# A change to a kernel

A Trainium2 kernel in raw Bass. Each change is traced through the code before it is run; then its result is given, and at the end why.

## The inputs

From the reference program:

~~~python
kernel_name = 'mk_seq_postln_d1_jaxref_r8_1ad984'
_drawn_inputs = setup_inputs
def setup_inputs(seed: int=0):
    np.random.seed(seed)
    _w = jnp.asarray
    def _L0_attn_setup():
        import jax, jax.numpy as jnp
        import numpy as np
        D_MODEL = 256
        N_HEADS = 32
        N_KV_HEADS = 8
        HEAD_DIM = D_MODEL // N_HEADS
        ROPE_BASE = 10000.0
        def _rope_cos_sin(seq_len, dtype):
            inv_freq = 1.0 / ROPE_BASE ** (jnp.arange(0, HEAD_DIM, 2, dtype=jnp.float32) / HEAD_DIM)
            t = jnp.arange(seq_len, dtype=jnp.float32)
            freqs = jnp.einsum('i,j->ij', t, inv_freq)
            emb = jnp.concatenate([freqs, freqs], axis=-1)
            return (jnp.cos(emb).astype(dtype), jnp.sin(emb).astype(dtype))
        def _rotate_half(x):
            x1, x2 = (x[..., :HEAD_DIM // 2], x[..., HEAD_DIM // 2:])
            return jnp.concatenate([-x2, x1], axis=-1)
        key = jax.random.key(seed)
        ks = jax.random.split(key, 5)
        B, S = (1, 256)
        x = jax.random.normal(ks[0], (B, S, D_MODEL), dtype=jnp.float32)
        sc = 1.0 / np.sqrt(D_MODEL)
        Wq = jax.random.normal(ks[1], (D_MODEL, D_MODEL), dtype=jnp.float32) * sc
        Wk = jax.random.normal(ks[2], (N_KV_HEADS * HEAD_DIM, D_MODEL), dtype=jnp.float32) * sc
        Wv = jax.random.normal(ks[3], (N_KV_HEADS * HEAD_DIM, D_MODEL), dtype=jnp.float32) * sc
        Wo = jax.random.normal(ks[4], (D_MODEL, D_MODEL), dtype=jnp.float32) * sc
        return {'x': x, 'Wq': Wq, 'Wk': Wk, 'Wv': Wv, 'Wo': Wo}
    _L0_attn_in = _L0_attn_setup()
    def _L0_ffn_setup():
        import jax, jax.numpy as jnp
        import numpy as np
        def _sparsify_2to4(h):
            B, S, I = h.shape
            g = h.reshape(B, S, I // 4, 4)
            a = jnp.abs(g)
            _, idx = jax.lax.top_k(a, 2)
            pos = jnp.arange(4)
            mask = (pos == idx[..., 0:1]) | (pos == idx[..., 1:2])
            return (g * mask.astype(g.dtype)).reshape(B, S, I)
        key = jax.random.key(seed)
        k1, k2, k3, k4 = jax.random.split(key, 4)
        B, S, H, I = (4, 256, 256, 1024)
        x = jax.random.normal(k1, (B, S, H), dtype=jnp.float32)
        w_gate = jax.random.normal(k2, (H, I), dtype=jnp.float32) / np.sqrt(H)
        w_up = jax.random.normal(k3, (H, I), dtype=jnp.float32) / np.sqrt(H)
        w_down = jax.random.normal(k4, (I, H), dtype=jnp.float32) / np.sqrt(I)
        return {'x': x, 'w_gate': w_gate, 'w_up': w_up, 'w_down': w_down}
    _L0_ffn_in = _L0_ffn_setup()
    _d = {'L0_attn_x': _L0_attn_in['x'], 'L0_attn_Wq': _L0_attn_in['Wq'], 'L0_attn_Wk': _L0_attn_in['Wk'], 'L0_attn_Wv': _L0_attn_in['Wv'], 'L0_attn_Wo': _L0_attn_in['Wo'], 'L0_ffn_w_gate': _L0_ffn_in['w_gate'], 'L0_ffn_w_up': _L0_ffn_in['w_up'], 'L0_ffn_w_down': _L0_ffn_in['w_down']}
    _x0 = _d['L0_attn_x']
    _d['L0_attn_x'] = jax.random.normal(jax.random.fold_in(jax.random.key(seed), 1), (8, 512, 256), dtype=_x0.dtype)
    del _x0
    return _d
def setup_inputs(seed=0):
    import zlib
    import numpy as np
    out = dict(_drawn_inputs(seed))
    spreads = {}
    factors = {}
    for name, (base, spread) in spreads.items():
        noise = np.random.default_rng([zlib.crc32(name.encode()), seed]).standard_normal(out[name].shape)
        drawn = base * np.exp(spread * noise) if base else spread * noise
        out[name] = jnp.asarray(drawn.astype(out[name].dtype))
    for name, factor in factors.items():
        out[name] = (out[name] * factor).astype(out[name].dtype)
    return out
~~~

## The kernel

This version passes the check below. Parts that the changes do not touch are left out, as marked.

~~~python
from contextlib import ExitStack
import numpy as np
import concourse.bass as bass
from concourse import mybir
F32 = mybir.dt.float32
BF16 = mybir.dt.bfloat16
ALU = mybir.AluOpType
ACT = mybir.ActivationFunctionType
AX = mybir.AxisListType
P = 128
B, S, D = 8, 512, 256
H, KV, HD = 32, 8, 8
I = 1024
TT = S // P
KC = D // P
QK = (H + KV) * HD
QKV = QK + KV * HD
GROUPS = H // 4
SLOTS = H
PARTS = 3
AUG = 96
# ... lines 22 to 24 left out
HALF = S // 2
WINDOW = (19, 3)
WO_AT, GU_AT, DN_AT = 0, 5, 17
# ... lines 28 to 37 left out
PT_ORDER = [(0, 0), (1, 0), (2, 0), (0, 2), (1, 2), (2, 2), (0, 1), (1, 1), (2, 1)]
LAG = {"A": 1, "M": 1, "B": 0, "F": -1}
ROPE_CHUNKS = ((0, P), (P, P), (2 * P, 32), (2 * P + 32, 32))
# ... lines 41 to 46 left out
class Batch:
    def __init__(self, first, r=None, stride=2):
        self.first, self.r, self.stride = first, r, stride
    def plus(self, n):
        return Batch(self.first + n, self.r, self.stride)
    @property
    def real(self):
        return self.r is not None or 0 <= self.first < B
    @property
    def parity(self):
        return self.first % 2
    def count(self, per, more):
        v = self.first * per + more
        return max(v, 0) if self.r is None else v + self.r * (self.stride * per)
    @property
    def index(self):
        return self.count(1, 0)
def mb_count(step, name):
    n = 0
    for stage in "AMBF":
        per = sum(1 for _, _, s in MB_USES if s == stage)
        b = step.plus(LAG[stage])
        n = n + (b.count(per, 0) if step.r is not None else per * min(max(b.first, 0), B))
    here = 0
    for _, use, stage in MB_USES:
        if step.plus(LAG[stage]).real:
            here += 1
        if use == name:
            return n + here
    raise KeyError(name)
class Unit:
    def __init__(self, batch, half):
        self.batch, self.half = batch, half
    @property
    def real(self):
        return self.batch.real
    def count(self, per, more):
        return self.batch.count(2 * per, per * self.half + more)
def units(step, slot):
    last, this = step.plus(-1), step
    for unit, at in ((Unit(last, 0), slot + SLOTS - WINDOW[0]), (Unit(last, 1), slot - WINDOW[1]),
                     (Unit(this, 0), slot - WINDOW[0])):
        if unit.real:
            yield unit, at
def ma_bank(name):
    return {"wo": 1, "dn": 0}[name] if name in ("wo", "dn") else (int(name[2:]) + 1) % 2
def ma_count(unit, name):
    at = {"wo": 0, "dn": 11}[name] if name in ("wo", "dn") else 2 + int(name[2:])
    v = unit.count(10, at)
    return v if unit.batch.r is not None else min(max(v, 1), 20 * B)
def ma_free(unit, name):
    v = ma_count(unit, name) - 2
    return v if unit.batch.r is not None else max(v, 0)
def steps(eng):
# ... lines 101 to 107 left out
def layer_kernel(nc, x, xT, wqkv, wo, wg, wu, wd, ident, cos, sin, out):
    nc.disable_value_cache = True
    with ExitStack() as ctx:
        def sb(name, shape, dt=F32):
            return ctx.enter_context(nc.sbuf_tensor(name, shape, dt))
        def ps(name, shape, dt=F32):
            return ctx.enter_context(nc.psum_tensor(name, shape, dt))
        def sem(name):
            return ctx.enter_context(nc.semaphore(name))
        wqkv_sb = sb("wqkv_sb", [P, KC, QKV])
# ... lines 118 to 121 left out
        id_f = sb("id_f", [P, P])
        id_b = sb("id_b", [P, P], BF16)
        cos_sb = sb("cos_sb", [P, TT, HD])
        sin_sb = sb("sin_sb", [P, TT, HD])
        half_neg = sb("half_neg", [P, 2])
# ... lines 127 to 133 stand in the diff
        k_stack = [sb(f"k_stack{n}", [P, KV, S], BF16) for n in range(2)]
        v_aug = [sb(f"v_aug{n}", [P, TT, KV, 32]) for n in range(2)]
        row_max = sb("row_max", [P, 2, 2, H // 2])
        max_rest = sb("max_rest", [P, 2, H // 2])
        neg_part = sb("neg_part", [P, 2, PARTS, H // 2], BF16)
# ... lines 139 to 143 left out
        feat_T = sb("feat_T", [P, KC, HALF])
# ... lines 145 to 149 left out
        gate = sb("gate", [P, 2, 256])
        hid = sb("hid", [P, 8, HALF])
        mag = sb("mag", [P, 4, 256])
        beats = sb("beats", [P, 6, 256], BF16)
        wins = sb("wins", [P, 4, 256], BF16)
        ps_m = ps("ps_m", [P, 2, 512])
        ps_s = ps("ps_s", [P, 2, 512])
        ps_o = ps("ps_o", [P, 512])
# ... lines 158 to 174 stand in the diff
        aug_in = [sem("aug_in0"), sem("aug_in1")]
        st_ready = sem("st_ready")
        exp_done = sem("exp_done")
        pv_done = sem("pv_done")
        oT_copied = sem("oT_copied")
        recip_made = sem("recip_made")
        summed = [sem("summed1"), sem("summed2")]
        stat_made = [sem("stat_made1"), sem("stat_made2")]
        var_made = [sem("var_made1"), sem("var_made2")]
        rstd_made = [sem("rstd_made1"), sem("rstd_made2")]
        ln_done = [sem("ln_done1"), sem("ln_done2")]
        tanh_done = sem("tanh_done")
        gate_made = sem("gate_made")
        mag_made = sem("mag_made")
        compared = sem("compared")
        wins_made = sem("wins_made")
        sparse_made = sem("sparse_made")
        rot_step = sem("rot_step")
        neg_step = sem("neg_step")
        wins_step = sem("wins_step")
        v_zeroed = sem("v_zeroed")
# ... lines 196 to 201 stand in the diff
            sp.dma_start(xT_sb[:], xT[0]).then_inc(xT_in, 16)
            for dst, src in ((id_f, ident), (cos_sb, cos), (sin_sb, sin)):
# ... lines 204 to 220 stand in the diff
                if store:
                    sp.wait_ge(ln_done[1], unit.count(2, 2))
                    sp.dma_start(dram, xr[:, sl, :]).then_inc(out_done, 16)
                else:
                    sp.wait_ge(out_done, unit.count(16, -16))
                    sp.dma_start(xr[:, sl, :], dram).then_inc(x_in, 16)
            def move_maxima(step, b, q):
                sp.wait_ge(mb_read, mb_count(step, f"mt{q}"))
                hf, hh = q // 2, q % 2
                sp.dma_start(q_stack[b.parity][AUG:AUG + 3, 16 * hh:16 * hh + 16, HALF * hf:HALF * hf + HALF],
                             neg_T[:, q % 2, :]).then_inc(aug_in[q % 2], 16)
            for step in steps(sp):
                bA, bM, bB, bF = (step.plus(LAG[s]) for s in "AMBF")
                if bF.real:
                    move_x(Unit(bF, 1), False)
                if bA.plus(1).real:
                    sp.wait_ge(mb_filled, mb_count(step, "qkv3"))
                    sp.dma_start(xT_sb[:], xT[bA.plus(1).index]).then_inc(xT_in, 16)
                if bB.real:
# ... lines 240 to 258 stand in the diff
                    move_x(Unit(bF, 1), True)
                if bM.real:
                    move_maxima(step, bM, 0)
            sp.wait_ge(out_done, 32 * B)
        @block.tensor
        def _(pe):
            pe.wait_ge(early_in, 16 * 4)
# ... lines 266 to 274 stand in the diff
            def key_scores(step, slot, i):
                b = step.plus(LAG["B"])
                g, pair, kt, hf = key_tile(slot, i)
                n = 4 * slot + i
                head = 4 * g + 2 * pair
# ... lines 280 to 287 stand in the diff
                if quad == 0:
                    pe.wait_ge(v_built, b.count(1, 1))
                if quad % 4 == 0:
                    pe.wait_ge(oT_copied, b.count(8, quad // 4))
                pe.wait_ge(exp_done, b.count(128, 4 * quad + 4))
                for i in range(4):
                    g, pair, kt, hf = key_tile(quad, i)
                    mm = nc.tensor.matmul(ps_o[32 * i:32 * i + 32, :], v_aug[b.parity][:, kt, g, :],
# ... lines 296 to 302 stand in the diff
                    for t in range(2):
                        for h in range(2):
                            mm = nc.tensor.transpose(mb[:, (2 * t + h) * P:(2 * t + h + 1) * P],
                                                     oT_sb[:, (2 * h + t) * P:(2 * h + t + 1) * P], id_f[:])
                elif name.startswith("oT"):
                    half = int(name[2:])
                    pe.wait_ge(mb_read, mb_count(step, "ott7" if half else "ott3"))
                    for kc in range(KC):
                        for t in range(2):
                            mm = nc.tensor.transpose(mb[:, (2 * kc + t) * P:(2 * kc + t + 1) * P],
                                                     o_sb[:, t, kc * P:(kc + 1) * P], id_f[:])
                elif name.startswith("xT"):
                    half = int(name[2:])
                    pe.wait_ge(ln_done[0], Unit(b, half).count(2, 2))
                    for kc in range(KC):
                        for t in range(2):
                            mm = nc.tensor.transpose(mb[:, (2 * kc + t) * P:(2 * kc + t + 1) * P],
                                                     xr[:, 2 * half + t, kc * P:(kc + 1) * P], id_f[:])
                elif name.startswith("qkv"):
# ... lines 322 to 333 stand in the diff
                        for tt in range(TT):
                            mm = nc.tensor.transpose(mb_b[0:w, k * S + tt * P:k * S + (tt + 1) * P],
                                                     part[:, i, tt, c * P:c * P + w], id_b[:])
                else:
                    q = int(name[2:])
                    pe.wait_ge(neg_made, b.count(4, q + 1))
                    pe.sem_inc(passed, 1)
                    for qt in range(2):
                        mm = nc.tensor.transpose(mb_b[0:PARTS * H // 2, qt * P:(qt + 1) * P],
                                                 neg_part[:, qt, :, :].rearrange("p a h -> p (a h)"), id_b[:])
                mm.then_inc(mb_filled, 1)
            def project(step, unit, i):
                t, kc = i // 2, i % 2
                if i == 0:
                    pe.wait_ge(weights_in, 16 * 4)
                    pe.wait_ge(ma_read, ma_free(unit, "wo"))
                    pe.wait_ge(mb_read, mb_count(step, f"oT{unit.half}"))
                mm = nc.tensor.matmul(ma[:, ma_bank("wo"), t * D:(t + 1) * D], feat_T[:, kc, t * P:(t + 1) * P],
                                      wo_sb[:, kc, :], start=(kc == 0), stop=(kc == KC - 1))
                if i == 3:
                    mm.then_inc(ma_filled, 1)
            def gate_up(step, unit, f, i):
                kc = i % 2
                if i == 0:
                    pe.wait_ge(ma_read, ma_free(unit, f"gu{f}"))
                if f == 0 and i == 0:
                    pe.wait_ge(mb_read, mb_count(step, f"xT{unit.half}"))
                mm = nc.tensor.matmul(ma[:, ma_bank(f"gu{f}"), (i // 2) * HALF:(i // 2 + 1) * HALF],
                                      (wg_sb, wu_sb)[i // 2][:, kc, f, :],
                                      feat_T[:, kc, :], start=(kc == 0), stop=(kc == KC - 1))
# ... lines 364 to 373 stand in the diff
                    mm.then_inc(ma_filled, 1)
            for step in steps(pe):
                bM, bB = step.plus(LAG["M"]), step.plus(LAG["B"])
                for slot in range(SLOTS):
                    for i in range(4):
                        if bB.real:
# ... lines 380 to 391 left out
                        for at, name, stage in MB_USES:
                            b = step.plus(LAG[stage])
                            if at == (slot, i) and b.real:
                                side_mb(step, name, b)
                    if bB.real and slot >= 1:
                        values(step, slot - 1)
                if bB.real:
# ... lines 399 to 407 stand in the diff
                if i == 0:
                    act.wait_ge(pv_done, b.count(32, slot - 1))
                act.wait_ge(st_ready, b.count(128, n + 1))
                nc.scalar.activation(prob[:, n % 8, :], ps_s[:, n % 2, :], ACT.Exp, scale=SCALE).then_inc(exp_done, 1)
            def output_copy(b, g, last_use):
                act.wait_ge(pv_done, b.count(32, 4 * g + 4))
                if last_use is not None:
                    act.wait_ge(mb_filled, last_use)
                nc.scalar.copy(oT_sb[:], ps_o[:]).then_inc(oT_copied, 1)
            def side(step, slot, i):
                for at, name, stage in MB_USES:
                    b = step.plus(LAG[stage])
                    if at != (slot, i) or not b.real or name.startswith("ott"):
                        continue
                    act.wait_ge(mb_filled, mb_count(step, name))
                    if name.startswith("qkv"):
                        tt = int(name[3:])
# ... lines 425 to 437 stand in the diff
                            cp = nc.scalar.copy(part_T[0:w, 2 * u:2 * u + len(chunks), :],
                                                mb_b[0:w, 0:len(chunks) * S].rearrange("p (k t) -> p k t", t=S))
                            cp.then_inc(mb_read, 1)
                        else:
                            nc.scalar.copy(part_T[0:P, 2 * u, :], mb_b[0:P, 0:S])
                            nc.scalar.copy(part_T[0:KV * HD, 2 * u + 1, :], mb_b[0:KV * HD, S:2 * S]).then_inc(mb_read, 1)
                    elif name.startswith("mt"):
# ... lines 445 to 447 left out
                        nc.scalar.copy(neg_T[:, q % 2, :], mb_b[0:n, 0:HALF]).then_inc(mb_read, 1)
                    else:
                        unit = Unit(b, int(name[2:]))
                        if name.startswith("xT"):
                            act.wait_ge(ma_filled, ma_count(unit, "wo"))
                        else:
                            act.wait_ge(ma_filled, ma_count(unit, "gu0") - 3 if unit.batch.r is not None else
                                        max(ma_count(unit, "gu0") - 3, 0))
                        nc.scalar.copy(feat_T[:].rearrange("p k t -> p (k t)"), mb[:, :]).then_inc(mb_read, 1)
            for step in steps(act):
                bB, bF = step.plus(LAG["B"]), step.plus(LAG["F"])
                for slot in range(SLOTS):
                    if slot == 1 and bF.real:
                        output_copy(bF, 7, mb_count(step.plus(-1), "ott6"))
                    if slot % 4 == 1 and slot >= 5 and bB.real:
                        g = slot // 4 - 1
                        prev = f"ott{g - 1}" if g else "ott7"
                        output_copy(bB, g, mb_count(step, prev) if g or bF.real else None)
                    for i in range(4):
                        if bB.real:
                            exps(step, slot, i)
                        for unit, at in units(step, slot):
                            if i == 0 and GU_AT < at <= GU_AT + 8:
                                f = at - GU_AT - 1
                                act.wait_ge(ma_filled, ma_count(unit, f"gu{f}"))
                                nc.scalar.activation(gate[:, f % 2, :], ma[:, ma_bank(f"gu{f}"), 0:HALF], ACT.Tanh,
                                                     scale=0.5).then_inc(tanh_done, 1)
                            if i == 3 and at in MAG_AT:
                                t = MAG_AT.index(at)
                                act.wait_ge(ma_read, ma_count(unit, f"gu{4 * t + 3}"))
                                act.wait_ge(compared, unit.count(2, t))
                                nc.scalar.activation(mag[:], hid[:, 4 * t:4 * t + 4, :], ACT.Abs).then_inc(mag_made, 1)
                        side(step, slot, i)
# ... lines 481 to 491 stand in the diff
                head, qt = max_tile(n)
                q = n // 32
                if n % 32 == 0:
                    dve.wait_ge(neg_made, b.count(4, q - 1))
# ... lines 496 to 498 left out
            def normalise_group(step, b, name):
                g = int(name[3:])
                dve.wait_ge(mb_filled, mb_count(step, name))
                t = mb[:, :].rearrange("p (t i c) -> p t i c", t=2, i=8)
                nc.vector.reciprocal(recip[:], t[:, :, :, HD]).then_inc(recip_made, 1)
                dve.wait_ge(recip_made, b.count(8, g + 1))
                o = o_sb[:, :, 64 * (g % 4):64 * (g % 4) + 64].rearrange("p t (i d) -> p t i d", i=8)
                nc.vector.tensor_tensor(o, t[:, :, :, 0:HD], recip[:].unsqueeze(3).broadcast_to([P, 2, 8, HD]),
                                        ALU.mult).then_inc(mb_read, 1)
            def residual(unit, norm, name):
                dve.wait_ge(ma_filled, ma_count(unit, name))
                first = 2 * unit.half
                sl = xr[:, first:first + 2, :]
                nc.vector.tensor_tensor(sl, ma[:, ma_bank(name), :].rearrange("p (k d) -> p k d", k=2), sl,
                                        ALU.add).then_inc(ma_read, 1)
                dve.wait_ge(ma_read, ma_count(unit, name))
                for k in range(2):
                    nc.vector.bn_stats(stats[:, first + k, :], xr[:, first + k, :]).then_inc(summed[norm], 1)
                    dve.wait_ge(summed[norm], unit.count(2, k + 1))
                    dve.sem_inc(passed, 1)
                    nc.vector.bn_aggr(mv[:, first + k, :], stats[:, first + k, :]).then_inc(stat_made[norm], 1)
            def normalise(unit, norm):
                dve.wait_ge(rstd_made[norm], unit.count(1, 1))
                for tt in (2 * unit.half, 2 * unit.half + 1):
                    nc.vector.tensor_scalar(xr[:, tt, :], xr[:, tt, :], mv[:, tt, 0:1], rstd[:, tt:tt + 1],
                                            ALU.subtract, ALU.mult).then_inc(ln_done[norm], 1)
            def swiglu(unit, f):
                dve.wait_ge(tanh_done, unit.count(8, f + 1))
                g, bank = gate[:, f % 2, :], ma_bank(f"gu{f}")
                nc.vector.scalar_tensor_tensor(out=g, in0=g, scalar=1.0, in1=ma[:, bank, 0:HALF],
                                               op0=ALU.add, op1=ALU.mult).then_inc(gate_made, 1)
                dve.wait_ge(gate_made, unit.count(8, f + 1))
                nc.vector.scalar_tensor_tensor(out=hid[:, f, :], in0=g, scalar=0.5, in1=ma[:, bank, HALF:2 * HALF],
                                               op0=ALU.mult, op1=ALU.mult).then_inc(ma_read, 1)
            def compare(unit, t):
                dve.wait_ge(mag_made, unit.count(2, t + 1))
                dve.wait_ge(wins_made, unit.count(2, t))
# ... lines 536 to 539 left out
            def sparsify(unit, t):
                dve.wait_ge(wins_made, unit.count(2, t + 1))
                for j, (op, bound) in enumerate(((ALU.is_ge, 2.0), (ALU.is_ge, 1.0), (ALU.is_ge, 0.0), (ALU.is_le, 1.0))):
                    h = hid[:, 4 * t + j, :]
                    last = nc.vector.scalar_tensor_tensor(out=h, in0=wins[:, j, :], scalar=bound, in1=h,
                                                          op0=op, op1=ALU.mult)
# ... lines 546 to 551 stand in the diff
                            row_maximum(bB, 4 * (slot + LEAD) + i)
                        if slot >= H - LEAD and bM.real:
                            row_maximum(bM, 4 * (slot + LEAD - H) + i)
                        for at, name, stage in MB_USES:
                            b = step.plus(LAG[stage])
                            if at == (slot, i) and b.real and name.startswith("ott"):
                                if name == "ott0" and bF.real:
                                    dve.wait_ge(mb_filled, mb_count(step, "oT1"))
                                if name == "ott4":
                                    dve.wait_ge(mb_filled, mb_count(step, "oT0"))
                                normalise_group(step, b, name)
                        for unit, at in units(step, slot):
# ... lines 564 to 568 left out
                            if i == 1 and GU_AT < at <= GU_AT + 8:
                                swiglu(unit, at - GU_AT - 1)
                            if i == 1 and at in COMPARE_AT:
                                compare(unit, COMPARE_AT.index(at))
                            if i == 3 and at in SPARSE_AT:
# ... lines 574 to 580 stand in the diff
            for n in range(2):
                nc.gpsimd.memset(v_aug[n][:], 0.0).then_inc(v_zeroed, 1)
            nc.gpsimd.memset(half_neg[:], -0.5)
            pool.wait_ge(v_zeroed, 2)
            nc.gpsimd.memset(v_aug[0][:, :, :, HD:HD + 1], 1.0)
            nc.gpsimd.memset(v_aug[1][:, :, :, HD:HD + 1], 1.0).then_inc(consts_set, 1)
            pool.wait_ge(early_in, 16 * 4)
            def build_v(step, b):
                pool.wait_ge(mb_read, mb_count(step, "qkv3"))
                pool.wait_ge(pv_done, b.plus(-2).count(32, 32))
                pool.sem_inc(passed, 1)
                nc.gpsimd.tensor_copy(v_aug[b.parity][:, :, :, 0:HD],
                                      v_raw[:].rearrange("p t (k d) -> p t k d", d=HD)).then_inc(v_built, 1)
            def split_negated(b, q, last_transposed):
                m = row_max[:, q % 2]
                if last_transposed is not None:
                    pool.wait_ge(mb_filled, last_transposed)
                pool.wait_ge(maxed, b.count(128, 32 * (q + 1)))
                pool.sem_inc(passed, 1)
                k = 4 * q
                nc.gpsimd.tensor_scalar(neg_part[:, :, 0, :], m, -1.0, None, ALU.mult).then_inc(neg_step, 1)
                pool.wait_ge(neg_step, b.count(16, k + 1))
                nc.gpsimd.tensor_tensor(max_rest[:], m, neg_part[:, :, 0, :], ALU.add).then_inc(neg_step, 1)
                pool.wait_ge(neg_step, b.count(16, k + 2))
                pool.sem_inc(passed, 1)
                nc.gpsimd.tensor_scalar(neg_part[:, :, 1, :], max_rest[:], -1.0, None, ALU.mult).then_inc(neg_step, 1)
                pool.wait_ge(neg_step, b.count(16, k + 3))
                nc.gpsimd.tensor_tensor(max_rest[:], max_rest[:], neg_part[:, :, 1, :], ALU.add).then_inc(neg_step, 1)
                pool.wait_ge(neg_step, b.count(16, k + 4))
                pool.sem_inc(passed, 1)
                nc.gpsimd.tensor_scalar(neg_part[:, :, 2, :], max_rest[:], -1.0, None, ALU.mult).then_inc(neg_made, 1)
            def inverse_std(unit, norm):
                pool.wait_ge(stat_made[norm], unit.count(2, 2))
                pool.sem_inc(passed, 1)
                sl = slice(2 * unit.half, 2 * unit.half + 2)
# ... lines 616 to 658 stand in the diff
                m01, m23, m02, m13, m03, m12 = (beats[:, k, :] for k in range(6))
                nc.gpsimd.tensor_tensor(wins[:, 0, :], m02, m03, ALU.add)
                nc.gpsimd.tensor_tensor(wins[:, 1, :], m13, m12, ALU.add)
                nc.gpsimd.tensor_tensor(wins[:, 2, :], m02, m12, ALU.add)
                nc.gpsimd.tensor_tensor(wins[:, 3, :], m03, m13, ALU.add).then_inc(wins_step, 1)
# ... lines 664 to 667 left out
                nc.gpsimd.tensor_tensor(wins[:, 3, :], wins[:, 3, :], m23, ALU.add).then_inc(wins_made, 1)
            for step in steps(pool):
                bA, bM, bB = (step.plus(LAG[s]) for s in "AMB")
                for slot in range(SLOTS):
# ... lines 672 to 677 left out
                            inverse_std(unit, 1)
                    if slot == 4 and bB.real:
                        split_negated(bB, 1, mb_count(step.plus(-1), "mt0"))
                    if slot in (12, 20) and bB.real:
# ... lines 682 to 692 stand in the diff
    x = np.asarray(L0_attn_x)
    wq = np.asarray(L0_attn_Wq).reshape(2, H // 2, HD, D).transpose(0, 2, 1, 3).reshape(H * HD, D)
    wk = np.asarray(L0_attn_Wk).reshape(2, KV // 2, HD, D).transpose(0, 2, 1, 3).reshape(KV * HD, D)
    wqkv = np.concatenate([wq, wk, np.asarray(L0_attn_Wv)], axis=0)
# ... lines 697 to 704 left out
    data = {
        "x": x,
        "xT": x.reshape(B, S, KC, P).transpose(0, 3, 2, 1),
        "wqkv": chunks(wqkv.T),
        "wo": chunks(np.asarray(L0_attn_Wo).T.reshape(4, 4, 2, HD, D).transpose(0, 2, 1, 3, 4).reshape(D, D)),
        "wg": hidden_tiles(np.asarray(L0_ffn_w_gate)),
# ... lines 711 to 724 left out
~~~

## The check

Each version is built for the chip and then run in the instruction-level simulator with its race detector on. The run must end, and the outputs must be finite and agree with the reference within bounds. A version can fail by a data race, a semaphore race, a deadlock, NaN or inf, wrong values, a read of memory that it has not written, or a refusal by the build. The simulator fills memory that was never written with NaN and refuses most reads of bytes that still belong to an earlier tile.

## Change 1, to the kernel above

~~~diff
--- before.py
+++ after.py
@@ -127,7 +127,7 @@
         xT_sb = sb("xT_sb", [P, KC, S])
         qk_sb = sb("qk_sb", [P, TT, QK])
         v_raw = sb("v_raw", [P, TT, KV * HD])
-        rot_s = sb("rot_s", [P, TT, P])
+        rot_s = [sb(f"rot_s{n}", [P, TT, w]) for n, w in enumerate((P, 32))]
         part = sb("part", [P, PARTS, TT, QK], BF16)
         part_T = sb("part_T", [P, len(PT_ORDER), S], BF16)
         q_stack = [sb(f"q_stack{n}", [P, H, S], BF16) for n in range(2)]
@@ -158,17 +158,21 @@
         ma = ps("ma", [P, 2, 512])
         mb = ps("mb", [P, 512])
         mb_b = mb[:, :].bitcast(BF16)
+        def qkv_bank(b, tt):
+            return (mb, ps_o, ps_s[:, 0, :], ps_s[:, 1, :])[tt] if b.r is None and b.first == 0 else mb
         early_in = sem("early_in")
         weights_in = sem("weights_in")
         consts_set = sem("consts_set")
-        k_zeroed = sem("k_zeroed")
         xT_in = sem("xT_in")
         x_in = sem("x_in")
         ma_filled, ma_read = sem("ma_filled"), sem("ma_read")
         mb_filled, mb_read = sem("mb_filled"), sem("mb_read")
         v_built = sem("v_built")
         parts_made = sem("parts_made")
-        stack_lo, stack_hi = sem("stack_lo"), sem("stack_hi")
+        first_q = sem("first_q")
+        first_q_step = sem("first_q_step")
+        first_k_step = sem("first_k_step")
+        stack_in = [sem("stack_in0"), sem("stack_in1")]
         scored = sem("scored")
         maxed = sem("maxed")
         neg_made = sem("neg_made")
@@ -196,6 +200,32 @@
         passed = sem("passed")
         out_done = sem("out_done")
         block = ctx.enter_context(nc.Block())
+        def rotate(eng, ops, chunk, done, n):
+            off, w = ROPE_CHUNKS[chunk]
+            q = qk_sb[:, :, off:off + w].rearrange("p t (d h) -> p t d h", d=HD)
+            heads = w // HD
+            s = rot_s[chunk // 2][:, :, 0:w].rearrange("p t (d h) -> p t d h", d=HD)
+            c_ = cos_sb[:].unsqueeze(3).broadcast_to([P, TT, HD, heads])
+            s_ = sin_sb[:].unsqueeze(3).broadcast_to([P, TT, HD, heads])
+            eng.wait_ge(done, n)
+            ops.tensor_tensor(s[:, :, 0:4], q[:, :, 4:8], s_[:, :, 0:4], ALU.mult)
+            ops.tensor_tensor(s[:, :, 4:8], q[:, :, 0:4], s_[:, :, 4:8], ALU.mult).then_inc(done, 1)
+            eng.wait_ge(done, n + 1)
+            ops.tensor_tensor(q, q, c_, ALU.mult).then_inc(done, 1)
+            eng.wait_ge(done, n + 2)
+            ops.tensor_tensor(q, q, s, ALU.add).then_inc(done, 1)
+        def split(eng, ops, cols, done, n, made):
+            q = qk_sb[:, :, cols]
+            for i in range(PARTS):
+                eng.wait_ge(done, n + 2 * i)
+                eng.sem_inc(passed, 1)
+                cast = ops.tensor_copy(part[:, i, :, cols], q)
+                if i == PARTS - 1:
+                    cast.then_inc(made, 1)
+                    break
+                cast.then_inc(done, 1)
+                eng.wait_ge(done, n + 2 * i + 1)
+                ops.tensor_tensor(q, q, part[:, i, :, cols], ALU.subtract).then_inc(done, 1)
         @block.sync
         def _(sp):
             sp.dma_start(wqkv_sb[:], wqkv).then_inc(early_in, 16)
@@ -204,17 +234,16 @@
                 sp.dma_start(dst[:], src).then_inc(early_in, 16)
             for dst, src in ((wo_sb, wo), (wg_sb, wg), (wu_sb, wu), (wd_sb, wd)):
                 sp.dma_start(dst[:], src).then_inc(weights_in, 16)
-            def scatter(b, chunk, half, done):
-                par = b.parity
+            def send_q(b, half, i):
+                for j in range(PARTS):
+                    row = 24 * i + 8 * j
+                    sp.dma_start(q_stack[b.parity][row:row + 8, 16 * half:16 * half + 16, :],
+                                 part_T[:, PT_ORDER.index((i, half)), :]).then_inc(stack_in[half], 16)
+            def send_k(b, half, j):
                 for i in range(PARTS):
-                    for j in range(PARTS):
-                        row = 24 * i + 8 * j
-                        src = part_T[:, PT_ORDER.index((i, chunk)), :]
-                        sp.dma_start(q_stack[par][row:row + 8, 16 * half:16 * half + 16, :],
-                                     src).then_inc(done, 16)
-                        src = part_T[32 * half:32 * half + 32, PT_ORDER.index((j, 2)), :]
-                        sp.dma_start(k_stack[par][row:row + 8, 4 * half:4 * half + 4, :],
-                                     src).then_inc(done, 16)
+                    row = 24 * i + 8 * j
+                    sp.dma_start(k_stack[b.parity][row:row + 8, 4 * half:4 * half + 4, :],
+                                 part_T[32 * half:32 * half + 32, PT_ORDER.index((j, 2)), :]).then_inc(stack_in[half], 16)
             def move_x(unit, store):
                 sl = slice(2 * unit.half, 2 * unit.half + 2)
                 dram = (out if store else x)[unit.batch.index].rearrange("(t p) d -> p t d", p=P)[:, sl, :]
@@ -240,19 +269,32 @@
                     move_maxima(step, bB, 1)
                 if bF.real:
                     move_x(Unit(bF, 0), True)
+                if bA.real:
+                    if bA.first < 2 and bA.r is None:
+                        sp.wait_ge(consts_set, 2)
+                    sp.wait_ge(pv_done, bA.plus(-2).count(32, 32))
+                    sp.wait_ge(mb_read, mb_count(step, "pT0"))
+                    send_q(bA, 0, 0)
+                    send_q(bA, 0, 1)
+                    sp.wait_ge(mb_read, mb_count(step, "pT1"))
+                    send_q(bA, 0, 2)
+                    send_k(bA, 0, 0)
+                    sp.wait_ge(mb_read, mb_count(step, "pT2"))
+                    send_k(bA, 0, 1)
+                    send_k(bA, 0, 2)
                 if bB.real:
                     move_maxima(step, bB, 2)
                 if bA.real:
-                    if bA.first < 2 and bA.r is None:
-                        sp.wait_ge(consts_set, 3)
-                    sp.wait_ge(pv_done, bA.plus(-2).count(32, 32))
-                    sp.wait_ge(mb_read, mb_count(step, "pT2"))
-                    scatter(bA, 0, 0, stack_lo)
+                    for j in range(PARTS):
+                        send_k(bA, 1, j)
                 if bB.real:
                     move_x(Unit(bB, 0), False)
                 if bA.real:
+                    sp.wait_ge(mb_read, mb_count(step, "pT3"))
+                    send_q(bA, 1, 0)
+                    send_q(bA, 1, 1)
                     sp.wait_ge(mb_read, mb_count(step, "pT4"))
-                    scatter(bA, 1, 1, stack_hi)
+                    send_q(bA, 1, 2)
                 if bB.real:
                     move_maxima(step, bB, 3)
                 if bF.real:
@@ -266,9 +308,9 @@
             def max_scores(b, n):
                 head, qt = max_tile(n)
                 if n == 0:
-                    pe.wait_ge(stack_lo, b.count(288, 288))
+                    pe.wait_ge(stack_in[0], b.count(288, 288))
                 if n == 32:
-                    pe.wait_ge(stack_hi, b.count(288, 288))
+                    pe.wait_ge(stack_in[1], b.count(288, 288))
                 pe.wait_ge(maxed, b.count(128, n - 1))
                 nc.tensor.matmul(ps_m[:, n % 2, :], q_stack[b.parity][0:AUG, head, qt * P:(qt + 1) * P],
                                  k_stack[b.parity][0:AUG, head // 4, :], start=True, stop=True).then_inc(scored, 1)
@@ -280,8 +322,8 @@
                 if slot % 8 == 0 and i == 0:
                     pe.wait_ge(aug_in[slot // 8 % 2], b.count(32, 16 * (slot // 16 + 1)))
                 pe.wait_ge(exp_done, b.count(128, n - 1))
-                nc.tensor.matmul(ps_s[:, n % 2, :], k_stack[b.parity][:, g, kt * P:(kt + 1) * P],
-                                 q_stack[b.parity][:, head:head + 2, HALF * hf:HALF * hf + HALF],
+                nc.tensor.matmul(ps_s[:, n % 2, :], k_stack[b.parity][0:AUG + 3, g, kt * P:(kt + 1) * P],
+                                 q_stack[b.parity][0:AUG + 3, head:head + 2, HALF * hf:HALF * hf + HALF],
                                  start=True, stop=True).then_inc(st_ready, 1)
             def values(step, quad):
                 b = step.plus(LAG["B"])
@@ -296,7 +338,10 @@
                                           prob[:, (4 * quad + i) % 8, :], start=(kt == 0), stop=(kt == 3))
                 mm.then_inc(pv_done, 1)
             def side_mb(step, name, b):
-                pe.wait_ge(mb_read, mb_count(step, name) - 1)
+                if name.startswith("qkv") and b.r is None and b.first == 0:
+                    pass
+                else:
+                    pe.wait_ge(mb_read, mb_count(step, name) - 1)
                 if name.startswith("ott"):
                     g = int(name[3:])
                     pe.wait_ge(oT_copied, b.count(8, g + 1))
@@ -322,12 +367,15 @@
                     tt = int(name[3:])
                     pe.wait_ge(xT_in, b.count(16, 16))
                     for kc in range(KC):
-                        mm = nc.tensor.matmul(mb[:, 0:QKV], xT_sb[:, kc, tt * P:(tt + 1) * P], wqkv_sb[:, kc, :],
+                        mm = nc.tensor.matmul(qkv_bank(b, tt)[:, 0:QKV], xT_sb[:, kc, tt * P:(tt + 1) * P], wqkv_sb[:, kc, :],
                                               start=(kc == 0), stop=(kc == KC - 1))
                 elif name.startswith("pT"):
                     u = int(name[2:])
-                    pe.wait_ge(consts_set, 3)
-                    pe.wait_ge(parts_made, b.count(1, 1))
+                    pe.wait_ge(consts_set, 2)
+                    if not (b.r is None and b.first == 0) or u > 0:
+                        pe.wait_ge(parts_made, b.count(1, 1))
+                    if b.r is None and b.first == 0:
+                        pe.wait_ge(first_q, 1 if u < 3 else 2)
                     pe.sem_inc(passed, 1)
                     for k, (i, c) in enumerate(PT_ORDER[2 * u:2 * u + 2]):
                         w = P if c < 2 else KV * HD
@@ -364,10 +412,11 @@
                 if i == 3:
                     mm.then_inc(ma_filled, 1)
             def down(unit, k):
-                t, n = k // 8, k % 8
+                t, n = k // 4 % 2, 4 * (k // 8) + k % 4
                 if k == 0:
                     pe.wait_ge(ma_read, ma_free(unit, "dn"))
-                    pe.wait_ge(sparse_made, unit.count(2, 2))
+                if k % 8 == 0:
+                    pe.wait_ge(sparse_made, unit.count(2, k // 8 + 1))
                 mm = nc.tensor.matmul(ma[:, ma_bank("dn"), t * D:(t + 1) * D], hid[:, n, t * P:(t + 1) * P],
                                       wd_sb[:, n, :], start=(n == 0), stop=(n == 7))
                 if k == 15:
@@ -399,9 +448,6 @@
                     values(step, SLOTS - 1)
         @block.scalar
         def _(act):
-            act.wait_ge(early_in, 16 * 4)
-            nc.scalar.mul(q_stack[1][:].bitcast(F32).rearrange("p h t -> p (h t)"),
-                          id_f[:, 0:1].broadcast_to([P, H * S // 2]), 0.0).then_inc(consts_set, 1)
             def exps(step, slot, i):
                 b = step.plus(LAG["B"])
                 n = 4 * slot + i
@@ -425,13 +471,13 @@
                         if tt == 0:
                             act.wait_ge(parts_made, b.count(1, 0))
                             act.wait_ge(v_built, b.count(1, 0))
-                        nc.scalar.copy(v_raw[:, tt, :], mb[:, QK:QKV])
-                        nc.scalar.copy(qk_sb[:, tt, :], mb[:, 0:QK]).then_inc(mb_read, 1)
+                        nc.scalar.copy(v_raw[:, tt, :], qkv_bank(b, tt)[:, QK:QKV])
+                        nc.scalar.copy(qk_sb[:, tt, :], qkv_bank(b, tt)[:, 0:QK]).then_inc(mb_read, 1)
                     elif name.startswith("pT"):
                         u = int(name[2:])
                         if u == 0:
-                            act.wait_ge(stack_lo, b.count(288, 0))
-                            act.wait_ge(stack_hi, b.count(288, 0))
+                            act.wait_ge(stack_in[0], b.count(288, 0))
+                            act.wait_ge(stack_in[1], b.count(288, 0))
                         chunks = PT_ORDER[2 * u:2 * u + 2]
                         if len({c < 2 for _, c in chunks}) == 1:
                             w = P if chunks[0][1] < 2 else KV * HD
@@ -481,11 +527,7 @@
         @block.vector
         def _(dve):
             for n in range(2):
-                nc.vector.memset(k_stack[n][:].bitcast(F32), 0.0).then_inc(k_zeroed, 1)
-            dve.wait_ge(k_zeroed, 2)
-            for n in range(2):
                 nc.vector.memset(k_stack[n][AUG:AUG + 3, :, :], 1.0)
-            nc.vector.memset(q_stack[0][:].bitcast(F32), 0.0)
             dve.wait_ge(early_in, 16 * 4)
             nc.vector.tensor_copy(id_b[:], id_f[:]).then_inc(consts_set, 1)
             def row_maximum(b, n):
@@ -546,6 +588,11 @@
                 last.then_inc(sparse_made, 1)
             for step in steps(dve):
                 bM, bB, bF = (step.plus(LAG[s]) for s in "MBF")
+                if step.r is None and step.first == -1:
+                    dve.wait_ge(mb_read, mb_count(step, "qkv3"))
+                    for half in range(2):
+                        rotate(dve, nc.vector, half, first_q_step, 7 * half)
+                        split(dve, nc.vector, slice(P * half, P * half + P), first_q_step, 7 * half + 3, first_q)
                 for slot in range(SLOTS):
                     for i in range(4):
                         if slot < H - LEAD and bB.real:
@@ -574,7 +621,7 @@
                                 sparsify(unit, SPARSE_AT.index(at))
                             if i == 1 and at == DN_AT + 4:
                                 residual(unit, 1, "dn")
-                            if i == 1 and at == DN_AT + 5:
+                            if i == 1 and at == DN_AT + 7:
                                 normalise(unit, 1)
         @block.gpsimd
         def _(pool):
@@ -616,43 +663,6 @@
                 nc.gpsimd.tensor_scalar(var_eps[:, sl], mv[:, sl, 1], EPS, None, ALU.add).then_inc(var_made[norm], 1)
                 pool.wait_ge(var_made[norm], unit.count(1, 1))
                 nc.gpsimd.tensor_tensor(rstd[:, sl], var_eps[:, sl], half_neg[:], ALU.pow).then_inc(rstd_made[norm], 1)
-            def rotate(step, b, k):
-                if k == 0:
-                    pool.wait_ge(mb_read, mb_count(step, "qkv3"))
-                off, w = ROPE_CHUNKS[k]
-                q = qk_sb[:, :, off:off + w].rearrange("p t (d h) -> p t d h", d=HD)
-                heads = w // HD
-                s = rot_s[:, :, 0:w].rearrange("p t (d h) -> p t d h", d=HD)
-                c_ = cos_sb[:].unsqueeze(3).broadcast_to([P, TT, HD, heads])
-                s_ = sin_sb[:].unsqueeze(3).broadcast_to([P, TT, HD, heads])
-                n = 3 * k
-                if n > 0:
-                    pool.wait_ge(rot_step, b.count(16, n))
-                nc.gpsimd.tensor_tensor(s[:, :, 0:4], q[:, :, 4:8], s_[:, :, 0:4], ALU.mult)
-                nc.gpsimd.tensor_tensor(s[:, :, 4:8], q[:, :, 0:4], s_[:, :, 4:8], ALU.mult).then_inc(rot_step, 1)
-                pool.wait_ge(rot_step, b.count(16, n + 1))
-                nc.gpsimd.tensor_tensor(q, q, c_, ALU.mult).then_inc(rot_step, 1)
-                pool.wait_ge(rot_step, b.count(16, n + 2))
-                nc.gpsimd.tensor_tensor(q, q, s, ALU.add).then_inc(rot_step, 1)
-            def split(step, b):
-                if not (b.r is None and b.first == 0):
-                    pool.wait_ge(mb_filled, mb_count(step.plus(-1), "pT4"))
-                n = 12
-                pool.wait_ge(rot_step, b.count(16, n))
-                pool.sem_inc(passed, 1)
-                for i in range(PARTS):
-                    cast = nc.gpsimd.tensor_copy(part[:, i], qk_sb[:])
-                    if i == PARTS - 1:
-                        cast.then_inc(parts_made, 1)
-                        break
-                    cast.then_inc(rot_step, 1)
-                    n += 1
-                    pool.wait_ge(rot_step, b.count(16, n))
-                    nc.gpsimd.tensor_tensor(qk_sb[:], qk_sb[:], part[:, i], ALU.subtract).then_inc(rot_step, 1)
-                    n += 1
-                    pool.wait_ge(rot_step, b.count(16, n))
-                    pool.sem_inc(passed, 1)
-                assert n == 16
             def count_wins(unit, t):
                 pool.wait_ge(compared, unit.count(2, t + 1))
                 pool.wait_ge(sparse_made, unit.count(2, t))
@@ -682,11 +692,22 @@
                         split_negated(bB, slot // 8 + 1, mb_count(step, f"mt{slot // 8}"))
                     if slot == 28 and bM.real:
                         split_negated(bM, 0, mb_count(step, "mt3") if bB.real else None)
-                    if bA.real and 3 <= slot < 3 + len(ROPE_CHUNKS):
-                        rotate(step, bA, slot - 3)
-                    if bA.real and slot == 7:
-                        split(step, bA)
-                        build_v(step, bA)
+                    if bA.real and slot == 3:
+                        pool.wait_ge(mb_read, mb_count(step, "qkv3"))
+                    if bA.real and bA.r is None and bA.first == 0:
+                        if slot == 3:
+                            rotate(pool, nc.gpsimd, 2, first_k_step, 0)
+                            rotate(pool, nc.gpsimd, 3, first_k_step, 3)
+                            split(pool, nc.gpsimd, slice(2 * P, QK), first_k_step, 6, parts_made)
+                            build_v(step, bA)
+                    elif bA.real:
+                        n = bA.plus(-1).count(16, 0)
+                        if 3 <= slot < 3 + len(ROPE_CHUNKS):
+                            rotate(pool, nc.gpsimd, slot - 3, rot_step, n + 3 * (slot - 3))
+                        if slot == 7:
+                            pool.wait_ge(mb_filled, mb_count(step.plus(-1), "pT4"))
+                            split(pool, nc.gpsimd, slice(0, QK), rot_step, n + 12, parts_made)
+                            build_v(step, bA)
 def kernel(L0_attn_x, L0_attn_Wq, L0_attn_Wk, L0_attn_Wv, L0_attn_Wo, L0_ffn_w_gate, L0_ffn_w_up, L0_ffn_w_down):
     import concourse.bacc as _bacc
     from concourse.bass_utils import run_bass_kernel_spmd as _run
~~~

### Trace

1. Hunks in order.
- `rot_s` becomes two buffers, widths 128 and 32.
- `qkv_bank` puts batch 0's four projections in `mb`, `ps_o`, `ps_s[0]`, `ps_s[1]`. `k_zeroed` goes. `first_q`, `first_q_step`, `first_k_step` and `stack_in[2]` come.
- `rotate` and `split` become functions that take an engine.
- `scatter` becomes `send_q`/`send_k`, and the SP order changes.
- `max_scores` waits on `stack_in`. `key_scores` reads `0:AUG + 3` instead of all 128 partitions.
- `side_mb` skips its wait for batch 0's qkv. `consts_set` goes from 3 to 2. pT gates on `first_q`.
- `down` reorders (t, n) and waits per half of `hid`.
- ACT loses the zeroing of `q_stack[1]`. DVE loses the zeroing of `k_stack` and `q_stack[0]`.
- DVE rotates and splits batch 0's q columns. `normalise` moves two slots later. Pool uses the shared functions.

2. `rot_s`: old size per partition is 4·128·4 = 2048 B, new is 2048 + 4·32·4 = 2560 B, so growth is 512 B. Chunks 0 and 1 use `rot_s[0]`; chunks 2 and 3 have w = 32 and use `rot_s[1]`. For batch 0, DVE takes index 0 and Pool index 1, so there is no sharing.

3. Batch 0 banks: can four qkv matmuls without `mb_read` waits overlap ACT reads in one bank? tt = 0..3 go to four different banks. pT0 then takes the ordinary wait, `mb_count - 1` = 4, so all four ACT reads are done before `mb` is written again. `QKV` = 320 + 64 = 384 columns, which fits 512. Later `ps_s` and `ps_o` writes by PE sit behind `aug_in`, whose chain runs through pT and mt, after those reads. Closed.

4. Batch 0 rotation on DVE, `first_q_step`. Half 0: waits 0, 1, 2, then split waits 3, 4, 5, 6, 7; increments are 3 in rotate plus 4 in split = 7. Half 1 starts at n = 7, and its split starts at 10. `first_q` reaches 2. Pool: chunk 2 uses n = 0, chunk 3 uses n = 3, split n = 6; the increments match. Columns 0:256 against 256:320 are disjoint in `qk_sb` and `part`.

5. pT gates in batch 0. u = 0 reads (0,0),(1,0), all half 0 q, so `first_q` 1 suffices. u = 1 reads (2,0),(0,2), behind `parts_made` 1 as well. u = 2 reads k parts, also behind `parts_made`. u = 3 and 4 read half 1 q, behind `first_q` 2. Does batch 1's ACT overwrite of `qk_sb` wait for DVE's half 1? ACT waited for `mb_filled` of pT3 earlier, which PE issued after `first_q` 2. Ordered.

6. `rot_step` for batch 1: `bA.plus(-1).count(16, 0)` = 0, and batch 0 adds nothing now. Each later batch adds 12 + 4 = 16. Consistent. `consts_set`: DVE's `id_b` gives 1 and Pool's `v_aug` memset gives 1. That makes 2, with the ACT increment removed, so `consts_set, 2` is right. The old first DVE wait on `k_zeroed` guarded only the removed memsets' overlap with the 1.0 rows.

7. `stack_in` totals. Half h gets three `send_q` calls of 3 DMAs and three `send_k` calls of 3: 18 × 16 = 288. `max_scores` waits for 288 more per batch, a full count, so no intermediate value is trusted. Sources: `send_q(bA,0,0)` and `(…,1)` read indices 0 and 1, after pT0. Index 2 and k index 3 come after pT1; 4 and 5 after pT2. Index 6 and 7 come after pT3, and 8 after pT4. Each matches its wait. The pT slots in `MB_USES` are left out, so whether the earlier SP waits hold back `move_maxima(step, bB, 2)` cannot be settled here.

8. Who writes the stacks now? Rows are `24 * i + 8 * j` with i, j in 0..2: 0, 8, 16, 24, 32, 40, 48, 56, 64, each eight rows tall. That covers partitions 0 to 71. The three rows 96 to 98 of `k_stack` come from `memset(k_stack[n][AUG:AUG + 3, :, :], 1.0)`, and those of `q_stack` from `move_maxima`. The removed lines were `memset(k_stack[n][:].bitcast(F32), 0.0)`, `memset(q_stack[0][:]…, 0.0)` and ACT's `nc.scalar.mul(q_stack[1]…, 0.0)`. They were the only printed writers of partitions 72 to 95 and 99 to 127.

9. Are the rest still read? `key_scores` now stops at `AUG + 3` = 99, so 99 to 127 are no longer read. But `max_scores` reads `q_stack[b.parity][0:AUG, head, …]` and `k_stack[b.parity][0:AUG, head // 4, :]`, with `AUG = 96` unchanged. Partitions 72 to 95 enter the contraction, 24 rows of both operands, with no writer. `key_scores` reads them too. Could another write reach them? Each DMA's destination is `row:row + 8`; 64 + 8 = 72 ends it. The printed start of the DVE, ACT and Pool blocks holds no other write to either stack. So the first `max_scores` of batch 0, late in the step with first = -1, reads bytes never written. Its operand rows are the simulator's NaN fill. This is independent of schedule.

10. `down`: k = 0..3 gives t = 0, n = 0..3; k = 4..7 gives t = 1, n = 0..3; k = 8..11 gives t = 0, n = 4..7; k = 12..15 gives t = 1, n = 4..7. `sparse_made` waits at k = 0 (first half) and k = 8 (second half) match the `hid` tiles 0..3 and 4..7. Both t groups lie in one bank, `ma[:, 0, …]`, on all 128 partitions. At k = 4, `start=(n == 0)` fires for t = 1 while t = 0 is still open. The Trainium skill's PSUM page says such a first matmul clears the written bits over the whole 2 KiB bank for the quadrants it writes. At k = 8 the t = 0 columns have clear bits, so n = 4 overwrites the sum of n = 0..3. Half the tokens of each unit would lose the first four hidden tiles. Before, t = 0 finished before t = 1 started, so this is new and certain.

11. `normalise(unit, 1)` at `DN_AT + 7` = 24: it follows the residual at 21 and waits for `rstd_made`, and the store waits for `ln_done[1]`. Mapped to slots, unit half 1 lands at 24 + 3 = 27 and half 0 at 24 + 19 - 32 = 11 of the next step. The deadlock risk is limited to waits already keyed by count; nothing printed closes a cycle.

12. Weighing: two certain faults. The `down` overwrite comes only after the first attention batch and its feed-forward. The read of partitions 72 to 95 comes at batch 0's first `max_scores`, well before it. Its cause is memory that was never written. The forecast is a failure by an unwritten read; NaN as the reported label is the nearest alternative.

Verdict before the run: it reads memory that it has not written, or goes out of bounds (chance of passing: 3 in 100).

### Result

The version read memory that it had not written, or went out of bounds.

~~~text
RuntimeError: Attempt to read data for sbuf tensor q_stack0 (id: 23) accessed memory that's partially uninitialized
~~~

## Trying a fix

Step 9 found this fault. The message's `q_stack0` is the operand of batch 0's `max_scores`, whose `0:AUG` takes in unwritten rows 72 to 95. A repair must leave no gap: `AUG = 72` closes both stacks without restoring long memsets. Step 10's `down` overwrite is mended too.

~~~diff
--- before.py
+++ after.py
@@ -19,5 +19,5 @@
 SLOTS = H
 PARTS = 3
-AUG = 96
+AUG = 72
 SCALE = HD ** -0.5
 EPS = 1e-5
@@ -413,9 +413,9 @@
                     mm.then_inc(ma_filled, 1)
             def down(unit, k):
-                t, n = k // 4 % 2, 4 * (k // 8) + k % 4
+                t, n = k // 8, k % 8
                 if k == 0:
                     pe.wait_ge(ma_read, ma_free(unit, "dn"))
-                if k % 8 == 0:
-                    pe.wait_ge(sparse_made, unit.count(2, k // 8 + 1))
+                if k in (0, 4):
+                    pe.wait_ge(sparse_made, unit.count(2, k // 4 + 1))
                 mm = nc.tensor.matmul(ma[:, ma_bank("dn"), t * D:(t + 1) * D], hid[:, n, t * P:(t + 1) * P],
                                       wd_sb[:, n, :], start=(n == 0), stop=(n == 7))
@@ -528,5 +528,5 @@
         def _(dve):
             for n in range(2):
-                nc.vector.memset(k_stack[n][AUG:AUG + 3, :, :], 1.0)
+                nc.vector.memset(k_stack[n][64:AUG + 3, :, :], 1.0)
             dve.wait_ge(early_in, 16 * 4)
             nc.vector.tensor_copy(id_b[:], id_f[:]).then_inc(consts_set, 1)
~~~

Rows 0 to 71 come from the DMAs and 72 to 74 from the memset and `move_maxima`. The memset from partition 64 ends before `consts_set` 2, so `send_k` overwrites 64 to 71 later. `down` finishes t = 0 before t = 1, still starting on half of `hid`. Risks are a left-out use of `AUG` and a hidden deadlock in the new SP order, where pT2's slot is not printed. Passing is likelier than not. Chance of passing: 80 in 100.

The patched version failed with a data race.

~~~text
PsumBankConflict: PSUM bank conflict (core 0): PE WRITE(ma) and the earlier Activation READ(ma) both use PSUM bank 5, partitions 0-31, and nothing orders them: the earlier instruction is Activation instruction #1423 and engine PE is only synchronized with Activation instructions through #1422. Two engines may not access one 2048-byte PSUM bank within the same 32-partition quadrant at the same time, reads included and whether or not their bytes overlap (here partitions 0-127 on Activation and 0-127 on PE): the bank is one single-ported RAM per partition and the hardware does not arbitrate. On trn2 the NEFF runs to completion and NRT reports TRAINIUM_NC_ERROR_TYPE_PSUM_COLLISION (NRT_EXEC_COMPLETED_WITH_ERR, code 1004), a colliding read can return corrupted data and a colliding Activation or DVE write is mostly dropped; measured for every pairing of a PE write, an Activation read or write and a DVE read or write in one block, clean across quadrants and across banks. Order the two with a semaphore wait, or put them on different banks. (neuron-cc's scheduler fences such pairs, in a pass 
~~~

### A second try, on top of the first

The unwritten read is gone; a fault that it hid now shows. `ma_bank` puts `dn` and `gu7` on one bank of `ma`. The last unit's `dn` would count 150 + 11 = 161, but no next `wo` runs, so `ma_count` clamps it to 160. `ma_free` then gives 158, the read of `gu6`, while `gu7` is 159. ACT's Tanh on `gu7` is thus unordered before `down`. That Tanh is likely instruction #1423. The old wait for `sparse_made` 2 ordered it through DVE; change 1's wait for the first half does not, and the first try kept that wait. A repair can wait for `gu7`'s `ma_read`, which follows `tanh_done` on DVE. In every other unit that count already equals `ma_free`, so naming `gu7` in `down` alters only the last unit.

~~~diff
--- before.py
+++ after.py
@@ -415,5 +415,5 @@
                 t, n = k // 8, k % 8
                 if k == 0:
-                    pe.wait_ge(ma_read, ma_free(unit, "dn"))
+                    pe.wait_ge(ma_read, ma_count(unit, "gu7"))
                 if k in (0, 4):
                     pe.wait_ge(sparse_made, unit.count(2, k // 4 + 1))
~~~

The last `down` now waits for `ma_read` 159, incremented by `swiglu` 7 after it waited for Tanh 7, so both reads of the bank are ordered before PE writes. Other units keep 10u + 9. No deadlock should come: the version before change 1 already waited here for the later `sparse_made` 2. The remaining risk is another fault hidden behind this one in the tail, which looks small. Chance of passing: 88 in 100.

The patched version passed the check.

The run bears out both patches together: the unwritten read and the bank conflict are cured, and the SP order did not deadlock. That `AUG = 72` suits left-out lines was a guess until this run. The `down` reorder was never run alone, and the patched version was not run on a chip. Four matmuls, not eight, now precede the second `sparse_made` wait. The clamp could instead be mended in `ma_free`. The second try speaks of both reads of the bank; there are three, one by Tanh 7 and two by `swiglu` 7, and the new wait orders all of them. That the first-half wait leaves Tanh 7 unordered rests on `SPARSE_AT`, which is left out; the second message bears it out.

## Why change 1 failed

Every partition in a matmul's contraction slice needs a writer, including rows between the data and the extra rows; the rule comes from the message and the stated check. Before the change, the full memsets and ACT's `nc.scalar.mul` protected rows 72 to 95 with zeros, which add nothing.

On a chip the same 24 rows would enter both score contractions with whatever SBUF held. The code settles that they are summed, but their contents there were not run.

The bank conflict has its own rule: two engines need an order between their accesses to one PSUM bank and quadrant, and a counted wait gives it only if it reaches the bank's last reader. The Trainium skill's PSUM page says that the hardware does not arbitrate such a pair. Before the change, the wait for the second half of `hid` covered the last unit, whose `ma_read` wait was one short.

The trace in hindsight. Steps 8 and 9 decided the first result; their premises hold. The first message settles that no left-out line wrote all of the bytes read in `q_stack0`.

Step 10 named a second fault by the bit rule. No run tested it alone, since the first try mended it before `down` could be reached. The patched version keeps t = 0 ahead of t = 1.

Step 10 matched the `sparse_made` waits to the `hid` tiles but did not ask what else the old full wait ordered. Recounting `ma_free` at the last unit would have shown that this wait stops at `gu6`, short of the bank's last readers.

Steps 3, 5 and 7 leaned on `MB_USES`, whose slots are left out; the passing run shows neither a deadlock nor a race there. Step 1 missed that ACT's `early_in` wait went too, along with its read of `id_f` in that zeroing.

To carry over. When a change removes the zeroing of a matmul operand, list the partitions that the remaining writes cover and compare them with the slice of every matmul that reads it, since narrowing one reader does not cover another. When it weakens a wait, list everything which that wait ordered, PSUM banks included, and recount clamped waits at the last unit.
